# A change to a kernel

A Trainium2 kernel in raw Bass. Each change is traced through the code before it is run; then its result is given, and at the end why.

## The inputs

From the reference program:

~~~python
kernel_name = 'mk_conv_preact_d4_conv_nchw384_r2_eb9fee'
~~~

The reference program's inputs, by name, type and shape:

~~~text
x: float32 [2, 192, 64, 64]
L0_conv_w_qkv: float32 [576, 192]
L0_conv_w_dw3: float32 [576, 1, 3, 3]
L0_conv_w_dw5: float32 [576, 1, 5, 5]
L0_conv_w_dw7: float32 [576, 1, 7, 7]
L0_conv_w_pconv: float32 [576, 1728]
L0_conv_w_proj: float32 [192, 192]
L0_conv_temperature: float32 [8, 1, 1]
L0_conv_attn_scales: float32 [3]
L1_conv_w_qkv: float32 [576, 192]
L2_conv_W_proj: float32 [416, 192]
L2_conv_b_proj: float32 [416]
L2_conv_A_log: float32 [192, 16]
L2_conv_D: float32 [192]
L2_conv_dt_bias: float32 [192]
L2_conv_W_out: float32 [192, 192]
L2_conv_b_out: float32 [192]
L3_conv_w: float32 [192, 1, 7, 7]
L3_conv_b: float32 [192]
~~~

## The kernel

This version passes the check below. Parts that the changes do not touch are left out, as marked.

~~~python
import concourse.bass as bass
from concourse import mybir
from contextlib import ExitStack
F32 = mybir.dt.float32
BF16 = mybir.dt.bfloat16
F16 = mybir.dt.float16
ALU = mybir.AluOpType
ACT = mybir.ActivationFunctionType
AX = mybir.AxisListType.X
B, C, H, W = 2, 192, 64, 64
HW = H * W
HC = C // 2
QKV = 3 * C
HD = 24
HH = HC // HD
EPS_GN = 1e-5
BH = 2 * B
NT = 3
KS = [3, 5, 7]
PHASES = 32
BLOCKS = 128
TAPROWS = 56
YS = 3
# ... lines 24 to 32 stand in the diff
NK = 14
NBLK = B * PHASES
N_STATE = 16
CH = 1024
POOL_STATES = [2, 6, 10, 14]
VECTOR_STATES = [n for n in range(N_STATE) if n not in POOL_STATES]
class Arena:
    def __init__(self, mem, size):
        self.mem, self.size, self.at = mem, size, 0
    def take(self, *dims):
        n = 1
        for d in dims:
            n *= d
        v = self.mem[:, self.at:self.at + n]
        self.at += n
        assert self.at <= self.size, (self.at, self.size)
        if len(dims) == 2:
            v = v.rearrange("p (a b) -> p a b", a=dims[0])
        if len(dims) == 3:
            v = v.rearrange("p (a b c) -> p a b c", a=dims[0], b=dims[1])
        return v
    def take16(self, *dims, dt=BF16):
        n = 1
        for d in dims:
            n *= d
        v = self.mem[:, self.at:self.at + n // 2].bitcast(dt)
        self.at += n // 2
        assert self.at <= self.size
        if len(dims) == 2:
            v = v.rearrange("p (a b) -> p a b", a=dims[0])
        if len(dims) == 3:
            v = v.rearrange("p (a b c) -> p a b c", a=dims[0], b=dims[1])
        return v
# ... lines 66 to 69 left out
def linear(nc, out, wa, wc, o0, t, src, n0, n):
    last = None
    if t < 2:
        lo = 64 * t
        nc.tensor.matmul(out, wa[:, o0:o0 + 128], src[:, t, n0:n0 + n], start=True, stop=False)
        return nc.tensor.matmul(out, wc[lo:lo + 64, o0:o0 + 128], src[lo:lo + 64, 2, n0:n0 + n], start=False, stop=True)
    for b in range(B):
        lo = 64 * b
        nc.tensor.matmul(out[lo:lo + 64], wa[:, o0 + 128:o0 + 192], src[:, b, n0:n0 + n], start=True, stop=False)
    for b in range(B):
        lo = 64 * b
        last = nc.tensor.matmul(out[lo:lo + 64], wc[lo:lo + 64, o0 + 128:o0 + 192], src[lo:lo + 64, 2, n0:n0 + n],
                                start=False, stop=True)
    return last
def build(nc, inp, out):
    with ExitStack() as ctx:
        SIZE = 53100
        mem = ctx.enter_context(nc.sbuf_tensor("mem", [128, SIZE], F32))
        ps = ctx.enter_context(nc.psum_tensor("ps", [128, 8, 512], F32))
        n_sem = [0]
        def sem(name):
            n_sem[0] += 1
            return ctx.enter_context(nc.semaphore(f"{name}_{n_sem[0]}"))
        sem.norm_steps = [0]
        sem.product = [sem(n) for n in ("product_weights_high_part", "product_weights_low_part", "product_x_high_part",
                                        "product_x_low_part", "product_in_psum", "product_added")]
        sem.product_uses = [0, 0]
        sem.attention = [sem(n) for n in ("attn_consts", "attn_chain", "attn_square_sums", "attn_roots", "attn_k_diagonal",
                                          "attn_k_broadcast", "attn_centred", "attn_exp")]
        sem.attention_steps = [0]
        sem.norm = ([sem("norm_x_loaded") for _ in range(NT)], sem("norm_consts"), sem("norm_moments"),
                    sem("norm_vector_chain"), sem("norm_averaged"), sem("norm_rooted"), sem("norm_var_ready"),
# ... lines 102 to 108 stand in the diff
        x2 = dram("x_after_1", [B, C, HW])
        xin = inp["x"].rearrange("b c h w -> b c (h w)")
        xout = out.rearrange("b c h w -> b c (h w)")
        ar = Arena(mem, SIZE)
        ident = ar.take(128)
        gacc = ar.take(BH, 3 * HC)
        attn_w = ar.take(BH, HC)
        stats = ar.take(NT * 8, 6)
        keep = ar.at
        def fresh():
# ... lines 119 to 125 stand in the diff
        vt = mem[:, early.at - NT * HW:early.at].bitcast(F16).rearrange("p (a t n) -> p a t n", a=2, t=NT)
        early = (early.take(HH), early.take(2), early.take(3), early.take(HD, HD), early.take(HD), early.take(2, C),
                 early.take16(128, dt=F16))
        layer0_pointwise(nc, sem, fresh(), ps, inp, d_dram, gacc, vpx, early, ident)
        ar = fresh()
        xt = ar.take(NT, HW)
        keep = ar.at
        layer0_attention(nc, sem, fresh(), ps, inp, vpx, vt, early, ident, gacc, attn_w, xin, xt, stats)
        x2_stored = layer1(nc, sem, fresh(), ps, inp, xt, x2, ident, gacc, attn_w, stats)
        layer2(nc, sem, fresh(), ps, inp, xt, x2, x2_stored, ident, stats)
        layer3(nc, sem, fresh(), ps, inp, xt, xout, planes_d, conv_d, stats)
def group_norm(nc, sem, ar, ps, inp, layer, ident, xt, x_dram=None, dst=None, phased=None, apply=True,
               more_sp=None, more_pool=None, ready_stats=None):
    gm = ar.take(2 * 192)
    stats = ar.take(NT * 8, 6)
    mv = ar.take(NT, 2)
    sq = ar.take(NT, 1)
    gst = ar.take(NT, 2)
    var = ar.take(NT)
# ... lines 145 to 150 left out
    before = sem.norm_steps[0]
    steps = (NT * 8 if ready_stats is None else 0) + NT + 1 + 4 + 7
    sem.norm_steps[0] = before + steps
    stats = stats if ready_stats is None else ready_stats
    dst = xt if dst is None else dst
# ... lines 156 to 159 left out
    with nc.Block() as block:
        @block.sync
        def _(sp):
            if x_dram is not None:
                for t in range(NT):
                    for p0, b, c0, n in pieces(t):
                        sp.dma_start(xt[p0:p0 + n, t, :], x_dram[b, c0:c0 + n, :]).then_inc(loaded[t], 16)
            if L == 0:
                sp.dma_start(ident, inp["ident"]).then_inc(consts, 16)
# ... lines 169 to 176 left out
        def _(dve):
# ... lines 178 to 182 left out
            for t in range(NT):
                if x_dram is not None:
                    dve.wait_ge(loaded[t], 16 * len(pieces(t)))
                for k in range(8 if ready_stats is None else 0):
                    last = nc.vector.bn_stats(stats[:, t * 8 + k, :], xt[:, t, 512 * k:512 * k + 512])
                    last.then_inc(chain, 1)
# ... lines 189 to 217 left out
            elif apply:
                nc.vector.tensor_scalar(dst[:, 0], xt[:, 0], rs[:, 0:1], nb[:, 0:1], ALU.mult, ALU.add).then_inc(normed[0], 1)
                nc.vector.tensor_scalar(dst[:, 1], xt[:, 1], rs[:, 1:2], nb[:, 1:2], ALU.mult, ALU.add).then_inc(normed[1], 1)
        @block.tensor
        def _(pe):
            pe.wait_ge(consts, 16 * (L + 2))
            pe.wait_ge(stat_done, L + 1)
            for t in range(NT):
                last = linear(nc, ps[:, t, 0:2], gm[:, 0:192], gm[:, 192:384], 0, t, mv, 0, 2)
            last.then_inc(averaged, 1)
        @block.scalar
        def _(act):
            act.wait_ge(ready, L + 1)
            nc.scalar.activation(sd, var, ACT.Sqrt).then_inc(rooted, 1)
            act.wait_ge(chain, before + steps)
            if phased is not None:
                for r in range(4):
                    o, x = by_phase(2, r)
                    nc.scalar.activation(o, x, ACT.Identity, bias=nb[:, 2:3], scale=rs[:, 2:3]).then_inc(normed[2], 1)
            elif apply:
# ... lines 238 to 244 stand in the diff
    group_norm(nc, sem, ar, ps, inp, 0, ident, raw, x_dram=xin, phased=xn)
    ar.at = at
# ... lines 247 to 253 stand in the diff
    wh = [ar.take16(2 * WB + MD, dt=F16) for _ in range(2)]
    stg = [ar.take16(2 * BP, 4 * BLOCKS, dt=F16) for _ in range(NSTG)]
    pw = xn.rearrange("p t n -> p (t n)")[:, 0:NK * QKV].bitcast(F16).rearrange("p (a k n) -> p a k n", a=2, k=NK)
    pw32 = xn.rearrange("p t n -> p (t n)")[:, NK * QKV:NK * QKV + NK // 2 * QKV].rearrange("p (k n) -> p k n", n=QKV)
    PW_AT = 28
    base_loaded = sem("l0_base_weights")
    pw_in = sem("l0_pconv_weights_loaded")
# ... lines 261 to 269 stand in the diff
    base_stored = [sem("l0_base_stored") for _ in range(NSTB)]
    w_loaded = [sem("l0_taps_loaded") for _ in range(NTB)]
    w_hi = sem("l0_taps_high_part")
    w_lo = sem("l0_taps_low_part")
    win_loaded = [sem("l0_window_loaded") for _ in range(NWIN)]
    dw_sum = sem("l0_depthwise_in_psum")
    dw_hi = sem("l0_depthwise_high_part")
    dw_lo = sem("l0_depthwise_low_part")
    d_stored = [sem("l0_depthwise_stored") for _ in range(NSTG)]
    def width(m):
        return 64 if m == 4 else 128
    def base_steps(n):
        m, k = n // BP, n % BP
        if m + 1 < NM and k < 4:
            return [(m + 1, 2 * k), (m + 1, 2 * k + 1)]
        return []
    def base_before(n, k):
# ... lines 287 to 297 stand in the diff
        return (w32[n % NTB].rearrange("p (c s) -> p c s", s=TAPS0)[0:64 + TAPROWS, :, 0:MD],
                [wh[n % 2][0:64 + TAPROWS, a * WB:a * WB + WB].rearrange("p (c s) -> p c s", s=YS * MD)[:, :, 2 * MD:3 * MD] for a in range(2)])
    def edge_taps(n, q):
        size, pitch = 8 * (q + 1), MD + PHASES - 8 * (q + 1)
        at = MD + 16 * (0, 1, 3)[q]
        src = w32[n % NTB].rearrange("p (c s) -> p c s", s=TAPS0)[0:64 + TAPROWS, :, at:at + 2 * size]
        dst = [wh[n % 2][0:64 + TAPROWS, a * WB + PHASES * q:a * WB + PHASES * q + WB].rearrange("p (c s) -> p c s", s=YS * MD)
               [:, :, 0:2 * pitch].rearrange("p c (o s) -> p c o s", o=2)[:, :, :, 0:size] for a in range(2)]
        return src.rearrange("p c (o s) -> p c o s", o=2), dst
    NTAP = 4
    def dw_banks(u):
        return 2 + 2 * (u % 3)
    def stg_part(n, k, a):
        return stg[n % NSTG][0:MD, :, 256 * a:256 * a + 256].rearrange("p (t q) n -> p t q n", t=2)[:, :, 2 * k:2 * k + 2]
    def dw_psum(u):
        return ps[0:MD, dw_banks(u):dw_banks(u) + 2, :].rearrange("p t (q n) -> p t q n", q=2)
    with nc.Block() as block:
        @block.sync
        def _(sp):
            def load_taps(n):
                for t in range(2):
                    sp.dma_start(w32[n % NTB][64 * t:64 * t + TAPROWS], inp["wd"][TAPROWS * t:TAPROWS * (t + 1), n * BP * TAPS0:(n + 1) * BP * TAPS0]
                                 ).then_inc(w_loaded[n % NTB], 16)
            def store_base(m, g):
                j = 8 * m + g
# ... lines 323 to 343 stand in the diff
                    sp.dma_start(d_dram[:, QKV * k + 2 * BP * n:QKV * k + 2 * BP * (n + 1)], stg[n % NSTG][PHASES * k:PHASES * (k + 1)]
                                 ).then_inc(d_stored[n % NSTG], 16)
            sp.dma_start(w, inp["wbase"]).then_inc(base_loaded, 16)
            sp.wait_ge(taps_cleared, NTB)
            for n in range(NTB):
# ... lines 349 to 357 stand in the diff
            for n in range(NBATCH):
                if n >= 1:
                    store_out(n - 1)
                if n + 2 < NBATCH:
                    if n >= 1:
                        sp.wait_ge(dw_sum, UPB * n)
                    if (n + 2) % BP == 0:
                        wait_stored((n + 2) // BP)
                    load_windows(n + 2)
                if n + NTB < NBATCH:
                    sp.wait_ge(w_lo, NTAP * (n + 1))
                    sp.wait_ge(w_hi, NTAP * (n + 1))
# ... lines 370 to 376 stand in the diff
                        if h:
                            sp.wait_ge(pw_lo, 1)
                        sp.dma_start(pw32, inp["pw"][:, NK // 2 * h:NK // 2 * (h + 1)]).then_inc(pw_in, 16)
            store_out(NBATCH - 1)
            for k in range(NSTG):
                sp.wait_ge(d_stored[k], 48 * (NBATCH // NSTG))
        @block.tensor
        def _(pe):
            def base(m, g):
                if m:
                    pe.wait_ge(base_lo, 2 * (8 * m + g))
                elif g >= 3:
                    pe.wait_ge(base_lo, 2 * (g - 2))
                c0, x = 128 * m, slice(512 * g, 512 * g + 512)
                for b in range(B):
                    nc.tensor.matmul(base_psum(m, g, b), w[:, 0, c0:c0 + width(m)], xn[:, b, x], start=True, stop=False)
                for b in range(B):
                    p = slice(64 * b, 64 * b + 64)
                    nc.tensor.matmul(base_psum(m, g, b), w[p, 1, c0:c0 + width(m)], xn[p, 2, x], start=False, stop=True).then_inc(base_sum, 1)
            def unit(n, k):
                u = UPB * n + k
                if u >= 3:
                    pe.wait_ge(dw_lo, u - 2)
                for pair in (2 * k, 2 * k + 1):
                    for o in (1, 0, 2):
                        lo, hi = 8 * (o == 0), BLOCKS - 8 * (o == 2)
# ... lines 403 to 413 stand in the diff
            for g in range(8):
                base(0, g)
            for n in range(NBATCH):
                for k in range(UPB):
# ... lines 418 to 424 stand in the diff
        @block.scalar
# ... lines 426 to 437 stand in the diff
                    act.wait_ge(dw_sum, UPB * (n - 1))
                else:
                    act.wait_ge(taps_cleared, NTB + 2 * (n + 1))
                src, dst = dense_taps(n)
                nc.scalar.copy(dst[0], src).then_inc(w_hi, 1)
                for q in range(3):
                    src, dst = edge_taps(n, q)
                    nc.scalar.copy(dst[0], src).then_inc(w_hi, 1)
            def unit(n, k):
                u = UPB * n + k
                act.wait_ge(dw_sum, u + 1)
                if k == 0 and n >= NSTG:
                    act.wait_ge(d_stored[n % NSTG], 48 * (n // NSTG))
                nc.scalar.copy(stg_part(n, k, 0), dw_psum(u)).then_inc(dw_hi, 1)
            taps(0)
            for g in range(8):
                base(0, g)
            for n in range(NBATCH):
                for k in range(UPB):
                    for m, g in base_before(n, k):
                        base(m, g)
                    unit(n, k)
                    if k == 1 and n + 1 < NBATCH:
                        taps(n + 1)
                if n in (PW_AT + 1, PW_AT + 4):
                    h = (n - PW_AT) // 3
                    act.wait_ge(pw_in, 16 * (h + 1))
# ... lines 465 to 481 stand in the diff
                nc.gpsimd.tensor_tensor(dst[1], src, dst[0], ALU.subtract).then_inc(w_lo, 1)
# ... lines 483 to 504 stand in the diff
                dve.wait_ge(dw_hi, u + 1)
                nc.vector.tensor_tensor(stg_part(n, k, 1), dw_psum(u), stg_part(n, k, 0), ALU.subtract).then_inc(dw_lo, 1)
            for k in range(NTB):
                nc.vector.memset(w32[k][32:64], 0.0).then_inc(taps_cleared, 1)
            for k in range(2):
                for a in range(2):
                    nc.vector.memset(wh[k][:, a * WB:a * WB + WB + MD * a].bitcast(F32), 0.0).then_inc(taps_cleared, 1)
            for g in range(8):
                base(0, g)
            for n in range(NBATCH):
                for k in range(UPB):
                    for m, g in base_before(n, k):
                        base(m, g)
                    unit(n, k)
                if n in (PW_AT + 2, PW_AT + 5):
                    h = (n - PW_AT) // 3
                    dve.wait_ge(pw_hi, h + 1)
                    half = slice(NK // 2 * h, NK // 2 * (h + 1))
                    nc.vector.tensor_tensor(pw[:, 1, half], pw32, pw[:, 0, half], ALU.subtract).then_inc(pw_lo, 1)
def layer0_pointwise(nc, sem, ar, ps, inp, d_dram, gacc, vpx, early, ident):
    NSLOT = 3
    pw = ar.take16(2, NK, QKV, dt=F16)
    dbuf = ar.take16(NSLOT, NK * 1024, dt=F16)
# ... lines 528 to 534 left out
    NJ = PHASES // 2
    HALF = QKV // 2
# ... lines 537 to 540 left out
    sem.loads = [(d_loaded[k % NSLOT][k // NSLOT], 48 * ((NJ - 1 - k % NSLOT) // NSLOT + 1)) for k in range(2 * NSLOT)]
# ... lines 542 to 547 left out
    sem.wproj = sem("l0_wproj_loaded")
# ... lines 549 to 551 left out
    with nc.Block() as block:
        @block.sync
        def _(sp):
            for j in range(NJ):
                if j >= NSLOT:
                    sp.wait_ge(acc_done, 4 * (j - NSLOT + 1))
                for f in range(2):
                    src, dst = d_dram[2 * j + f], dbuf[:, j % NSLOT, :, 512 * f:512 * f + 512]
                    sp.dma_start(dst[:, 0:NK - 1], src[0:128 * (NK - 1)].rearrange("(k p) n -> p k n", p=128)).then_inc(d_loaded[j % NSLOT][f], 16)
                    for h in range(2):
                        sp.dma_start(dst[64 * h:64 * h + 64, NK - 1], src[128 * (NK - 1):3 * QKV]).then_inc(d_loaded[j % NSLOT][f], 16)
# ... lines 563 to 570 left out
        def _(pe):
# ... lines 572 to 584 left out
            def gram(i):
# ... lines 586 to 588 left out
                for h in range(2):
                    ins = nc.tensor.matmul(ps[0:HC, 4 + b, HC * h:HC * h + HC], x[:, h * HC:(h + 1) * HC], x[:, C + h * HC:C + (h + 1) * HC],
                                           start=(f == 0 and h == 0), stop=(f == PHASES - 1), skip_group_check=True)
# ... lines 592 to 601 left out
            for b in range(B):
                for x in range(2):
                    for h in range(2):
                        c0 = C * x + HC * h
                        ins = nc.tensor.matmul(ps[0:HC, 6, 4 * x + 2 * b + h:4 * x + 2 * b + h + 1], sqsum[:, b, c0:c0 + HC], ones,
# ... lines 607 to 625 left out
        def _(act):
            nc.scalar.copy(ident16, ident)
            for i in range(NBLK):
# ... lines 629 to 633 left out
                nc.scalar.copy(qkv[:, i % 2, 0:HALF], ps[:, bank, 0:HALF])
                nc.scalar.copy(qkv[:, i % 2, HALF:2 * C], ps[:, bank + 1, 0:2 * C - HALF])
                main, rest = v_parts(i)
                nc.scalar.copy(main[:, 0], ps[:, bank + 1, 2 * C - HALF:2 * C - HALF + 128])
                nc.scalar.copy(rest[:, 0], ps[:, bank + 1, 2 * C - HALF + 128:HALF]).then_inc(qkv_out, 1)
            act.wait_ge(gram_sum, NBLK)
            nc.scalar.copy(gacc[0:HC, :, HC:2 * HC].rearrange("p (b h) c -> p b h c", b=B),
                           ps[0:HC, 4:6, 0:2 * HC].rearrange("p b (h c) -> p b h c", h=2))
            act.wait_ge(norm_sum, 1)
            nc.scalar.copy(gacc[0:HC, 0, 0:2 * BH], ps[0:HC, 6, 0:2 * BH])
def layer0_attention(nc, sem, ar, ps, inp, vpx, vt, early, ident, gacc, attn_w, xin, xt, stats):
    x_loaded = sem("l0_x_loaded")
    bm, temp, scl, tri, order, wp, ident16 = early
    attention(nc, sem, ar, ps, inp, ident, gacc, attn_w, 0, (bm, temp, scl, tri, order), (xt, xin, x_loaded), (vpx, vt, ident16))
    mm = ar.take(3 * C)
    m_sum = sem("l0_m_in_psum")
    with nc.Block() as block:
# ... lines 651 to 660 left out
        def _(act):
            act.wait_ge(m_sum, 1)
            nc.scalar.copy(mm.rearrange("p (b c) -> p b c", b=3), ps[:, 0:3, 0:C])
# ... lines 664 to 668 left out
def attention(nc, sem, ar, ps, inp, ident, gacc, attn_w, layer, constants, load=None, turn=None):
# ... lines 670 to 692 left out
    ar.at = at
# ... lines 694 to 697 left out
    with nc.Block() as block:
        @block.sync
        def _(sp):
            if load is not None:
                for t in range(NT):
                    for p0, b, c0, n in pieces(t):
                        sp.dma_start(load[0][p0:p0 + n, t, :], load[1][b, c0:c0 + n, :]).then_inc(load[2], 16)
        @block.tensor
        def _(pe):
            def turned(i):
                f0, t = 4 * (i // NT), i % NT
                if i >= NT:
                    pe.wait_ge(v_out, i - NT + 1)
                for a in range(2):
                    for q in range(4):
                        ins = nc.tensor.matmul(ps[:, 2 + 2 * t + a, 128 * q:128 * q + 128], vpx[:, a, f0 + q, t], ident16,
# ... lines 714 to 720 left out
            for i in range(NT, NT * PHASES // 4 if layer == 0 else NT):
                turned(i)
        @block.scalar
        def _(act):
            def out_of_psum(i):
                act.wait_ge(v_sum, i + 1)
                g, t = i // NT, i % NT
                nc.scalar.copy(vt[:, :, t, 512 * g:512 * g + 512], ps[:, 2 + 2 * t:4 + 2 * t, :]).then_inc(v_out, 1)
# ... lines 729 to 734 left out
            for i in range(3 * NT, NT * PHASES // 4 if layer == 0 else 3 * NT):
                out_of_psum(i)
        @block.vector
        def _(dve):
# ... lines 739 to 746 left out
            idb = bc(ident[P_, 0:HC].unsqueeze(1), [HC, BH, HC])
            if layer == 0:
                step(V.tensor_copy(ssq[P_].rearrange("p x b -> p (x b)"), gacc[P_, 0, 0:2 * BH]))
            for x, lo in ((0, 0), (1, 2 * HC)) if layer else ():
                step(V.tensor_tensor(tmp[P_], gacc[P_, :, lo:lo + HC], idb, ALU.mult))
# ... lines 752 to 758 left out
            step(V.tensor_tensor(sc[P_], gacc[P_, :, HC:2 * HC], ps[P_, 0, 0:BH * HC].rearrange("p (a c) -> p a c", a=BH), ALU.mult))
# ... lines 760 to 779 left out
            for k, top in enumerate(parts):
# ... lines 781 to 789 left out
                dst = wsum if k == 0 else em
                step(V.tensor_tensor(dst[P_], em[P_], bc(se[P_].unsqueeze(2), [HC, BH, HD]), ALU.mult))
# ... lines 792 to 797 left out
def product_block(nc, sem, ar, ps, tag, src, w, ia, ic, xt, stats, x_from=None, x_to=None, x_wait=None, bias=None,
# ... lines 799 to 801 left out
    w16 = [ar.take16(w.free_size(), dt=F16) for _ in range(2)]
    if parts is None:
        x16 = [ar.take16(2 * NT, 512, dt=F16).rearrange("p (s t) n -> p s t n", s=2) for _ in range(2)]
# ... lines 805 to 809 left out
    sem.product_uses[0] = use + 1
    sem.product_uses[1] = splits + (parts is None)
# ... lines 812 to 817 left out
    def operand(xa, t, k):
        return x16[k % 2][:, xa, t] if parts is None else parts[xa][:, t, 512 * k:512 * k + 512]
# ... lines 820 to 822 left out
    with nc.Block() as program:
        @program.sync
        def _(sp):
            if x_from is not None:
                sp.wait_ge(x_wait[0], x_wait[1])
            for h in range(4):
                s = slice(1024 * h, 1024 * h + 1024)
                if x_from is not None:
                    if h >= 2:
                        sp.wait_ge(added, q0 + 2 * NT * (h - 1))
                    for t in range(NT):
                        for p0, b, c0, n in pieces(t):
                            sp.dma_start(xr[p0:p0 + n, h % 2, t], x_from[b, c0:c0 + n, s]).then_inc(loaded[h % 2], 16)
                elif x_to is not None:
                    sp.wait_ge(added, q0 + 2 * NT * (h + 1))
                    for t in range(NT):
                        for p0, b, c0, n in pieces(t):
                            sp.dma_start(x_to[b, c0:c0 + n, s], xt[p0:p0 + n, t, s]).then_inc(stored, 16)
        @program.tensor
        def _(pe):
# ... lines 843 to 845 left out
            for k in range(NK):
# ... lines 847 to 855 left out
                for t in range(2):
                    for n, (a, xa) in enumerate(PASSES):
                        nc.tensor.matmul(out[t], w16[a][:, ia[t]:ia[t] + 128], operand(xa, t, k), start=(n == 0), stop=False)
                for n, (a, xa) in enumerate(PASSES):
                    for t in range(2):
                        p = slice(64 * t, 64 * t + 64)
                        ins = nc.tensor.matmul(out[t], w16[a][p, ic:ic + 128], operand(xa, 2, k)[p], start=False, stop=(n == 2))
# ... lines 863 to 865 left out
                for n, (a, xa) in enumerate(PASSES):
                    for b in range(B):
                        nc.tensor.matmul(out[64 * b:64 * b + 64], w16[a][:, ia[b] + 128:ia[b] + C], operand(xa, b, k), start=(n == 0), stop=False)
                for n, (a, xa) in enumerate(PASSES):
                    for b in range(B):
                        p = slice(64 * b, 64 * b + 64)
                        ins = nc.tensor.matmul(out[p], w16[a][p, ic + 128:ic + C], operand(xa, 2, k)[p], start=False, stop=(n == 2))
                ins.then_inc(summed, 1)
        @program.scalar
        def _(act):
            def high(k):
                if k >= 2:
                    act.wait_ge(summed, q0 + NT * (k - 1))
                nc.scalar.copy(x16[k % 2][:, 0], src[:, :, 512 * k:512 * k + 512]).then_inc(x_hi, 1)
# ... lines 880 to 895 left out
        def _(pool):
            for k in range(NK if parts is None else 0):
                pool.wait_ge(x_hi, k0 + k + 1)
                nc.gpsimd.tensor_tensor(x16[k % 2][:, 1], src[:, :, 512 * k:512 * k + 512], x16[k % 2][:, 0], ALU.subtract).then_inc(x_lo, 1)
# ... lines 900 to 925 left out
def layer1(nc, sem, ar, ps, inp, xt_, x2, ident, gacc, attn_w, stats):
    xn = ar.take(NT, HW)
    at = ar.at
    group_norm(nc, sem, ar, ps, inp, 1, ident, xt_, dst=xn, ready_stats=stats)
    ar.at = at
# ... lines 931 to 950 left out
    with nc.Block() as block:
# ... lines 952 to 958 left out
        def _(pe):
            for k in range(NB + 1):
                if k < NB:
                    if k >= 2:
                        pe.wait_ge(tout, k - 1)
                    for m, t in enumerate(SRC):
                        ins = nc.tensor.transpose(ps[:, k % 2, 128 * m:128 * m + 128], xn[:, t, 128 * k:128 * k + 128], ident)
# ... lines 966 to 978 left out
            for b in range(B):
                for rb, _, c0, n in parts(b):
                    for kb in range(2):
                        kn = 64 if kb else 128
                        ins = nc.tensor.matmul(ps[0:n, 4 + 2 * b + rb, 0:2 * C], xx[0:kn, 2 * b + kb, c0:c0 + n],
# ... lines 984 to 1002 left out
        def _(act):
            for k in range(NB):
                act.wait_ge(tsum, k + 1)
                nc.scalar.copy(xt[:, k % 2, :], ps[:, k % 2, 0:2 * C]).then_inc(tout, 1)
            act.wait_ge(xxsum, 1)
            nc.scalar.copy(xx.rearrange("p (b r) c -> p b r c", b=B)[:, :, 0, :],
                           ps[:, 2, 0:2 * C].rearrange("p (b c) -> p b c", b=B)).then_inc(xxout, 1)
            nc.scalar.copy(xx.rearrange("p (b r) c -> p b r c", b=B)[0:64, :, 1, :],
                           ps[0:64, 3, 0:2 * C].rearrange("p (b c) -> p b c", b=B)).then_inc(xxout, 1)
            act.wait_ge(tts, 1)
            nc.scalar.copy(tt.rearrange("p (b r) c -> p b r c", b=B)[:, :, 0, :],
                           ps[:, 4:8, 0:2 * C].rearrange("p (b r) c -> p b r c", b=B)[:, :, 0, :])
            nc.scalar.copy(tt.rearrange("p (b r) c -> p b r c", b=B)[0:64, :, 1, :],
                           ps[0:64, 4:8, 0:2 * C].rearrange("p (b r) c -> p b r c", b=B)[:, :, 1, :]).then_inc(tto, 1)
            act.wait_ge(gsum, 1)
            nc.scalar.copy(gacc[0:HC, :, 0:2 * HC], ps[0:HC, 0:4, 0:2 * HC])
            nc.scalar.copy(gacc[0:HC, :, 2 * HC:3 * HC], ps[0:HC, 4:8, 0:HC])
    ar.at = at + 2 * 2 * C + B * 2 * C + 2 * 2 * C + B * 2 * 2 * C + 2 * C + HH
    attention(nc, sem, ar, ps, inp, ident, gacc, attn_w, 1, (bm1,))
# ... lines 1022 to 1029 left out
    with nc.Block() as block:
        @block.tensor
        def _(pe):
            for bh in range(BH):
                ins = nc.tensor.transpose(ps[0:HC, 0, bh * HC:(bh + 1) * HC], attn_w[0:HC, bh, :], ident[0:HC, 0:HC])
# ... lines 1035 to 1044 left out
        def _(act):
            act.wait_ge(a_sum, 1)
            nc.scalar.copy(awt[0:HC], ps[0:HC, 0, 0:BH * HC].rearrange("p (a c) -> p a c", a=BH)).then_inc(a_out, 1)
            act.wait_ge(m_sum, 1)
            nc.scalar.copy(ma, ps[:, 1:3, 0:C])
            for b in range(B):
                nc.scalar.copy(mc[64 * b:64 * b + 64], ps[64 * b:64 * b + 64, 3 + b, 0:C]).then_inc(m_out, 1)
    return product_block(nc, sem, ar, ps, "l1", xn, mm, (0, C), 2 * C, xt_, stats, x_to=x2)
def layer2(nc, sem, ar, ps, inp, xt, x2, x2_stored, ident, stats):
# ... lines 1054 to 1062 left out
    b3 = ar.take16(HW)
    hs = ar.take(N_STATE)
    bc_d = nc.dram_tensor("l2_bc", [B, 2 * N_STATE, HW], F32).ap()
# ... lines 1066 to 1070 left out
    ar.at = at
    w16 = [ar.take16(2, NPR, dt=F16) for _ in range(2)]
    x16 = [ar.take16(2 * NT, 512, dt=F16).rearrange("p (s t) n -> p s t n", s=2) for _ in range(2)]
    assert ar.at <= ring_at
    ar.at = ring_at
# ... lines 1076 to 1082 left out
    ar.at = at
# ... lines 1084 to 1086 left out
    def load_weights(sp):
        sp.dma_start(stage[0:96], inp["sel2"]).then_inc(sel_loaded, 16)
        for dst, src in ((wst[:, 0], inp["w2a"]), (wst[:, 1], inp["w2c"]), (woa, inp["wo2a"]), (woc, inp["wo2c"]),
                          (cols[:, 0:15], inp["cols2"]), (na, inp["alog2"]), (bias_s, inp["bcbias2"])):
            sp.dma_start(dst, src).then_inc(loaded, 16)
# ... lines 1092 to 1096 left out
    group_norm(nc, sem, norm_at, ps, inp, 2, ident, xt, more_sp=load_weights, more_pool=convert_selector, ready_stats=stats)
# ... lines 1098 to 1129 left out
    with nc.Block() as block:
# ... lines 1131 to 1147 left out
        def _(pe):
# ... lines 1149 to 1159 left out
            for k in range(NK2):
# ... lines 1161 to 1163 left out
                def by_image(i, c0):
                    out = bank(i)
                    for n, (a, xa) in enumerate(PASSES):
                        for b in range(B):
                            nc.tensor.matmul(out[64 * b:64 * b + 64], w16[a][:, 0, c0:c0 + 64], x[:, xa, b], start=(n == 0), stop=False)
                    for n, (a, xa) in enumerate(PASSES):
                        for b in range(B):
                            p = slice(64 * b, 64 * b + 64)
                            ins = nc.tensor.matmul(out[p], w16[a][p, 1, c0:c0 + 64], x[p, xa, 2], start=False, stop=(n == 2))
                    ins.then_inc(summed, 1)
                def two_tiles(i, c0):
                    for t in range(2):
                        for n, (a, xa) in enumerate(PASSES):
                            nc.tensor.matmul(bank(i + t), w16[a][:, 0, c0:c0 + 128], x[:, xa, t], start=(n == 0), stop=False)
                    for n, (a, xa) in enumerate(PASSES):
                        for t in range(2):
                            p = slice(64 * t, 64 * t + 64)
                            ins = nc.tensor.matmul(bank(i + t), w16[a][p, 1, c0:c0 + 128], x[p, xa, 2], start=False, stop=(n == 2))
# ... lines 1182 to 1198 left out
        def _(act):
            def high(k):
                if k >= 2:
                    act.wait_ge(summed, NOUT * (k - 1))
                nc.scalar.copy(x16[k % 2][:, 0], xn[:, :, 512 * k:512 * k + 512]).then_inc(x_hi, 1)
            def out(k, i, dst, bias):
                act.wait_ge(summed, NOUT * k + i + 1)
                nc.scalar.activation(dst[:, 512 * k:512 * k + 512], ps[:, (NOUT * k + i) % 8, :], ACT.Identity, bias=bias, scale=1.0 / WSCALE
# ... lines 1207 to 1266 left out
    ar.at = ring_at
# ... lines 1268 to 1287 left out
    py = ps[:, 6:8, :]
# ... lines 1289 to 1292 left out
    def vector_count(t, j, n):
        return len(VECTOR_STATES) * (j + NCH * t) + VECTOR_STATES.index(n) + 1
    def pool_count(t, j, n):
        return len(POOL_STATES) * (j + NCH * t) + POOL_STATES.index(n) + 1
# ... lines 1297 to 1300 left out
    def pool_slot(n):
        return POOL_STATES.index(n) % 2
    with nc.Block() as block:
        @block.sync
        def _(sp):
            def spread(dst, row, t, j, done):
                for h in range(2):
                    b = t if t < 2 else h
                    sp.dma_start(dst[64 * h:64 * h + 64], bc_d[b, row, j * CH:j * CH + CH].partition_broadcast(64)).then_inc(done, 16)
# ... lines 1310 to 1323 left out
        def _(pe):
# ... lines 1325 to 1330 left out
            def accumulate(t, j, n):
# ... lines 1332 to 1334 left out
                for a in range(2):
                    ins = nc.tensor.matmul(py[:, a, :], ident, hh[:, n % 4, 512 * a:512 * a + 512],
# ... lines 1337 to 1353 left out
        def _(act):
            def keep_state(t, j, n):
                act.wait_ge(scan_done, count(t, j, n) + 3)
                nc.scalar.copy(hs[:, n:n + 1], hh[:, n % 4, CH - 1:CH]).then_inc(carried, 1)
# ... lines 1358 to 1362 left out
            def chunk(t, j, first=False, last=False):
                for n in range(N):
# ... lines 1365 to 1385 left out
                    if last and t + 1 < NT:
# ... lines 1387 to 1394 left out
            for t in range(NT):
# ... lines 1396 to 1402 left out
                chunk(t, NCH - 1, last=True)
# ... lines 1404 to 1419 left out
        def _(dve):
# ... lines 1421 to 1446 left out
            def chunk(t, j, first=False, last=False):
                for n in range(N):
# ... lines 1449 to 1453 left out
                    if n == 1 and not first:
                        add_y(t, j, halves(y[:, t, bass.ds((j - 1) * CH, CH)]), 2 * t + 1 + last)
# ... lines 1456 to 1460 left out
                    if last and t + 1 < NT:
# ... lines 1462 to 1466 left out
            for t in range(NT):
# ... lines 1468 to 1472 left out
                chunk(t, NCH - 1, last=True)
            add_y(NT - 1, NCH, halves(y[:, NT - 1, HW - CH:HW]), 2 * NT)
    ar.at = at
    bo = cols[:, 0:15].rearrange("p (t k) -> p t k", t=NT)[:, :, 4]
    product_block(nc, sem, ar, ps, "l2", y, wo, (0, 0), C, xt, stats, x_from=x2, x_wait=x2_stored, bias=bo)
def layer3(nc, sem, ar, ps, inp, xt, xout, planes_d, conv_d, stats):
# ... lines 1479 to 1482 left out
    M3 = PHASES
    WC = BP * YS * M3
    pl = ar.take16(2, TAPROWS * 2 * PLANE, dt=F16)
    cv = pl.rearrange("p a n -> p (a n)").bitcast(F32)[:, 0:NT * HW].rearrange("p (t n) -> p t n", t=NT)
    pl = pl.rearrange("p a (c r h n) -> p a c r h n", r=4, h=2, n=PLANE)
    wh = ar.take16(2, NB3 * WC, dt=F16)
    at = ar.at
    win = ar.take16(NW, BP, PITCH, dt=F16)
    end = ar.at
    ar.at = at
    w32 = [ar.take(3 * WC) for _ in range(2)]
    ar.at = max(ar.at, end)
# ... lines 1495 to 1526 left out
    def grid(v):
        return v.rearrange("p c r h (y x) -> p (c r h) y x", x=8)[:, :, 1:17]
    def flat(v):
        return v.rearrange("p f (y x) -> p f y x", x=8)
    def taps_of(n, q, o, t, a):
        c0 = (n * BP + q) * YS * M3 + o * M3
        return wh[64 * t:64 * t + TAPROWS, a, c0:c0 + M3]
    def bank(n):
        return 2 * (n % 4)
    def load_taps(sp, i):
        sp.dma_start(w32[i % 2][0:64 + TAPROWS], inp["wd3"][:, 3 * WC * i:3 * WC * (i + 1)]).then_inc(tap_in[i % 2], 16)
# ... lines 1538 to 1541 left out
    with nc.Block() as block:
        @block.sync
        def _(sp):
            sp.dma_start(bias, inp["b3"]).then_inc(bias_in, 16)
            for t in range(NT):
# ... lines 1547 to 1551 left out
                for p0, b, c0, n in pieces(t):
                    sp.dma_start(planes_d[b, c0:c0 + n].rearrange("c f n -> c (f n)"),
# ... lines 1554 to 1558 left out
            for n in range(NB3):
# ... lines 1560 to 1563 left out
                for t in range(2):
                    for b in range(B):
                        c0 = CB * n + BP * t
                        sp.dma_start(win[64 * t:64 * t + TAPROWS, n % NW, :, 2 * PLANE * b:2 * PLANE * b + 2 * PLANE],
                                     planes_d[b, c0:c0 + BP].rearrange("c f n -> f c n")).then_inc(win_in[n % NW], 16)
# ... lines 1569 to 1571 left out
            for t in range(NT):
# ... lines 1573 to 1575 left out
                for p0, b, c0, n in pieces(t):
                    sp.dma_start(cv[p0:p0 + n, t], conv_d[b, c0:c0 + n]).then_inc(conv_in[t], 16)
            for t in range(NT):
                for h in range(2):
                    s = slice(HW // 2 * h, HW // 2 * (h + 1))
                    sp.wait_ge(added, 8 * t + 4 * h + 4)
                    for p0, b, c0, n in pieces(t):
                        sp.dma_start(xout[b, c0:c0 + n, s], xt[p0:p0 + n, t, s]).then_inc(out_stored, 16)
            sp.wait_ge(out_stored, 128)
        @block.tensor
        def _(pe):
            for n in range(NB3):
# ... lines 1588 to 1593 left out
                for h in range(2):
                    for o in range(YS):
                        for i, (a, xa) in enumerate(((0, 0), (1, 0), (0, 1))):
                            for j in range(4):
                                for t in range(2):
                                    x = win[64 * t:64 * t + TAPROWS, n % NW, 4 * h + j].rearrange("p (b h n) -> p b h n", b=B, h=2)
                                    out = ps[M3 * j:M3 * j + M3, bank(n) + t, 256 * h:256 * h + 256].rearrange("p (b n) -> p b n", b=B)
                                    ins = nc.tensor.matmul(out, taps_of(n, 4 * h + j, o, t, a), x[:, :, xa, 8 * o:8 * o + 128],
# ... lines 1602 to 1605 left out
        def _(act):
# ... lines 1607 to 1612 left out
            def taps(i):
                act.wait_ge(tap_in[i % 2], 16 * (i // 2 + 1))
                nc.scalar.copy(wh[0:64 + TAPROWS, 0, 3 * WC * i:3 * WC * (i + 1)], w32[i % 2][0:64 + TAPROWS]).then_inc(tap_hi, 1)
            def shift_right(t):
                k = t % 2
                act.wait_ge(x_lo, 4 * (t + 1))
                nc.scalar.copy(grid(pl[:, k, 8:11])[:, :, :, 1:8], grid(pl[:, k, 5:8])[:, :, :, 0:7]).then_inc(shifted, 1)
# ... lines 1620 to 1626 left out
            for n in range(NB3):
# ... lines 1628 to 1630 left out
                nc.scalar.copy(stg[:, n % NSTG, :].rearrange("p (t n) -> p t n", t=2), ps[:, bank(n):bank(n) + 2, :]).then_inc(conv_out, 1)
                act.wait_ge(conv_out, n + 1)
                for b in range(B):
                    dst = conv_d[b, CB * n:CB * n + CB].rearrange("(g j) (f n) -> (j f) g n", j=4, f=M3)
                    act.dma_start(dst, stg[:, n % NSTG, :].rearrange("p (g b n) -> p g b n", g=4, b=B)[:, :, b]).then_inc(conv_stored[n % NSTG], 16)
        @block.gpsimd
        def _(pool):
            def taps(i):
                pool.wait_ge(tap_hi, i + 1)
                s = slice(3 * WC * i, 3 * WC * (i + 1))
                q = slice(0, 64 + TAPROWS)
                nc.gpsimd.tensor_tensor(wh[q, 1, s], w32[i % 2][q], wh[q, 0, s], ALU.subtract).then_inc(tap_lo, 1)
# ... lines 1643 to 1645 left out
        def _(dve):
# ... lines 1647 to 1661 left out
            for t in range(NT):
# ... lines 1663 to 1671 left out
                V.tensor_copy(grid(pl[:, k, 11:14])[:, :, :, 0:7], grid(pl[:, k, 0:3])[:, :, :, 1:8]).then_inc(shifted, 1)
# ... lines 1673 to 1687 left out
def layouts(v):
    import numpy as np
    f = np.float32
    o = {"x": v["x"], "ident": np.eye(128, dtype=f)}
# ... lines 1692 to 1700 left out
    wd = np.zeros((2, TAPROWS, QKV // 2, TAPS0), f)
    place = {(1, q, ro): 32 * q + 8 * ro for q in range(3) for ro in range(4)}
    for q in range(3):
        for m in range(q + 1):
            place[0, q, m] = MD + 16 * (0, 1, 3)[q] + 8 * m
            place[2, q, 3 - q + m] = MD + 16 * (0, 1, 3)[q] + 8 * (q + 1) + 8 * m
    rows = [(0, p, r) for p in range(8) for r in range(4)]
    rows += [(-1, p, r) for p in (5, 6, 7) for r in range(4)] + [(1, p, r) for p in (0, 1, 2) for r in range(4)]
    for n, (s, p, r) in enumerate(rows):
        for o_, q, po, ro in np.ndindex(YS, 3, 8, 4):
            dy, dx, k = 4 * (o_ - 1) + r - ro, 8 * s + p - po, KS[q] // 2
            if max(abs(dy), abs(dx)) <= k:
                for t in range(2):
                    wd[t, n, :, place[o_, q, ro] + po] = dws[q].reshape(-1, 2, BP, *dws[q].shape[1:])[:, t, :, dy + k, dx + k].reshape(-1)
    o["wd"] = wd.reshape(2 * TAPROWS, QKV // 2 * TAPS0)
    pT = v["L0_conv_w_pconv"].T
    pT = np.concatenate([pT, pT[-64:]], 0)
    o["pw"] = pT.reshape(NK, 128, QKV).transpose(1, 0, 2)
# ... lines 1719 to 1743 left out
    w3 = v["L3_conv_w"][:, 0].reshape(C // (2 * BP), 2, BP, 7, 7)
    wd3 = np.zeros((64 + TAPROWS, C // (2 * BP), BP, YS, PHASES), f)
# ... lines 1746 to 1751 left out
    o["wd3"] = wd3.reshape(64 + TAPROWS, C // 2 * YS * PHASES)
    o["b3"] = packed_vec(v["L3_conv_b"])
    return o
def kernel(**inputs):
# ... lines 1756 to 1760 left out
    for name, a in layouts({k: np.asarray(a) for k, a in inputs.items()}).items():
        a = np.ascontiguousarray(a)
        arrays[f"in_{name}"] = a
        aps[name] = nc.dram_tensor(f"in_{name}", a.shape, mybir.dt.from_np(a.dtype), kind="ExternalInput").ap()
    res = nc.dram_tensor("out_0", (B, C, H, W), F32, kind="ExternalOutput").ap()
# ... lines 1766 to 1768 left out
~~~

## The check

Each version is built for the chip and then run in the instruction-level simulator with its race detector on. The run must end, and the outputs must be finite and agree with the reference within bounds. A version can fail by a data race, a semaphore race, a deadlock, NaN or inf, wrong values, a read of memory that it has not written, or a refusal by the build. The simulator fills memory that was never written with NaN and refuses most reads of bytes that still belong to an earlier tile. The race detector takes semaphore waits and drains, with what follows from them, as order. Queue order serves between TensorE's matmuls and transposes, except in the row-tile case below; on another engine it does not order a compute instruction's write after an earlier compute instruction's read, whatever the distance. It also counts as data races, when nothing orders them, two engines on one PSUM bank and 32-partition quadrant, reads included; two matmuls from different row tiles of one tiling mode into one bank and quadrant; and two Pool instructions in which different Q7 cores both read or both write the same 16 partitions, the cores being counted from each operand's start partition. A wait on an engine's compute instruction covers its earlier compute instructions. Most reads of SBUF or PSUM bytes last written under another tensor's name are refused, padding included.

## Change 1, to the kernel above

~~~diff
--- before.py
+++ after.py
@@ -24,9 +24,9 @@
 MD = 3 * PHASES
 PLANE = 18 * 8
 PITCH = 4 * PLANE
-PITCH0 = 4 * BLOCKS
+PLANE0 = 16 * 9
+PITCH0 = 4 * PLANE0
 TAPS0 = 2 * MD
-SHIFTED = [0, 1, 2, 5, 6, 7]
 BP = 8
 UPB = BP // 2
 NBATCH = QKV // (2 * BP)
@@ -102,7 +102,8 @@
                     [sem("norm_tile_done") for _ in range(NT)])
         def dram(name, shape):
             return nc.dram_tensor(name, shape, F32).ap()
-        base_d = nc.dram_tensor("base_phases", [TAPROWS, QKV, PITCH0], F16).ap()
+        base_flat = nc.dram_tensor("base_phases", [PHASES * QKV * PITCH0], F16).ap()
+        base_d = base_flat.rearrange("(f c n) -> f c n", f=PHASES, c=QKV)
         d_dram = nc.dram_tensor("depthwise_out", [PHASES, 3 * QKV, 4 * BLOCKS], F16).ap()
         planes_d = nc.dram_tensor("l3_planes", [B, C, TAPROWS, 2 * PLANE], F16).ap()
         conv_d = dram("l3_conv", [B, C, HW])
@@ -119,7 +120,7 @@
             a = Arena(mem, SIZE)
             a.at = keep
             return a
-        layer0_depthwise(nc, sem, fresh(), ps, inp, xin, ident, base_d, d_dram, gacc)
+        layer0_depthwise(nc, sem, fresh(), ps, inp, xin, ident, base_d, base_flat, d_dram, gacc)
         vpx = mem[:, SIZE - NT * HW:SIZE].bitcast(F16).rearrange("p (a f t c) -> p a f t c", a=2, f=PHASES, t=NT)
         early = Arena(mem, SIZE - NT * HW)
         early.at = early.size - 1400
@@ -238,7 +239,7 @@
                 nc.scalar.activation(dst[:, 2], xt[:, 2], ACT.Identity, bias=nb[:, 2:3],
                                      scale=rs[:, 2:3]).then_inc(normed[2], 1)
     return rs, nb
-def layer0_depthwise(nc, sem, ar, ps, inp, xin, ident, base_d, d_dram, spare):
+def layer0_depthwise(nc, sem, ar, ps, inp, xin, ident, base_d, base_flat, d_dram, spare):
     xn = ar.take(NT, HW)
     at = ar.at
     raw = ar.take(NT, HW)
@@ -247,7 +248,6 @@
     NM, NSTB, NWIN, NSTG, NTB = 5, 4, 3, 3, 3
     w = spare.rearrange("p a c -> p (a c)").rearrange("p (a c) -> p a c", a=2)
     stb = ar.take16(NSTB, 4, PITCH0, dt=F16)
-    ext = ar.take16(len(SHIFTED), 4, PITCH0, dt=F16)
     win = ar.take16(NWIN, BP, PITCH0, dt=F16)
     WB = BP * YS * MD
     w32 = [ar.take(BP * TAPS0) for _ in range(NTB)]
@@ -261,9 +261,7 @@
     pw_hi = sem("l0_pconv_weights_high")
     pw_lo = sem("l0_pconv_weights_low")
     taps_cleared = sem("l0_taps_cleared")
-    ext_cleared = sem("l0_shifted_cleared")
-    ext_done = sem("l0_base_shifted")
-    ext_stored = [sem("l0_shifted_stored") for _ in SHIFTED]
+    pads_cleared = sem("l0_base_pads_cleared")
     base_sum = sem("l0_base_in_psum")
     base_hi = sem("l0_base_high_part")
     base_lo = sem("l0_base_low_part")
@@ -287,11 +285,8 @@
         steps = base_steps(n)
         return steps[k // 2:k // 2 + 1] if k % 2 == 0 else []
     def stb_part(m, g, a, b):
-        return stb[0:width(m), (8 * m + g) % NSTB, :, BLOCKS * (2 * a + b):BLOCKS * (2 * a + b) + BLOCKS]
-    def shifts_to(m, g):
-        return len(SHIFTED) * m + sum(q <= g for q in SHIFTED)
-    def grid(v):
-        return v.rearrange("p r (h y x) -> p (r h) y x", h=4, x=8)
+        plane = stb[0:width(m), (8 * m + g) % NSTB, :, PLANE0 * (2 * a + b):PLANE0 * (2 * a + b) + PLANE0]
+        return plane.rearrange("p r (y x) -> p r y x", x=9)[:, :, :, 1:9]
     def base_psum(m, g, b):
         return ps[0:width(m), (2 * (g % 3) if m == 0 else 0) + b, :]
     def dense_taps(n):
@@ -323,21 +318,15 @@
                 sp.wait_ge(base_lo, 2 * j + 2)
                 sp.dma_start(base_d[4 * g:4 * g + 4, 128 * m:128 * m + width(m)].rearrange("r c n -> c r n"),
                              stb[0:width(m), j % NSTB]).then_inc(base_stored[j % NSTB], 16)
-            def store_shifted(m, g):
-                if g in SHIFTED:
-                    row = 32 + 4 * (g - 5) if g >= 5 else 44 + 4 * g
-                    sp.wait_ge(ext_done, shifts_to(m, g))
-                    sp.dma_start(base_d[row:row + 4, 128 * m:128 * m + width(m)].rearrange("r c n -> c r n"),
-                                 ext[0:width(m), SHIFTED.index(g)]).then_inc(ext_stored[SHIFTED.index(g)], 16)
             def wait_stored(m):
                 for slot in range(NSTB):
                     sp.wait_ge(base_stored[slot], 32 * (m + 1))
-                for slot in range(len(SHIFTED)):
-                    sp.wait_ge(ext_stored[slot], 16 * (m + 1))
             def load_windows(n):
                 slot, c0 = n % NWIN, 2 * BP * n
                 for t in range(2):
-                    sp.dma_start(win[64 * t:64 * t + TAPROWS, slot], base_d[:, c0 + BP * t:c0 + BP * t + BP]).then_inc(win_loaded[slot], 16)
+                    for row, f0, nf, shift in ((0, 0, 32, 0), (32, 20, 12, -1), (44, 0, 12, 1)):
+                        src = base_flat[f0 * QKV * PITCH0 + shift:(f0 + nf) * QKV * PITCH0 + shift].rearrange("(f c n) -> f c n", f=nf, c=QKV)
+                        sp.dma_start(win[64 * t + row:64 * t + row + nf, slot], src[:, c0 + BP * t:c0 + BP * t + BP]).then_inc(win_loaded[slot], 16)
             def store_out(n):
                 sp.wait_ge(dw_lo, UPB * (n + 1))
                 for k in range(3):
@@ -349,9 +338,6 @@
                 load_taps(n)
             for g in range(8):
                 store_base(0, g)
-                if g:
-                    store_shifted(0, g - 1)
-            store_shifted(0, 7)
             wait_stored(0)
             for n in range(2):
                 load_windows(n)
@@ -370,7 +356,6 @@
                     load_taps(n + NTB)
                 for m, g in base_steps(n):
                     store_base(m, g)
-                    store_shifted(m, g)
                 for h in range(2):
                     if n == PW_AT + 3 * h:
                         sp.wait_ge(base_sum, 2 * 8 * NM)
@@ -403,11 +388,11 @@
                         for i, (a, xa) in enumerate(((0, 0), (1, 0), (0, 1))):
                             for t in range(2):
                                 p = slice(64 * t, 64 * t + TAPROWS)
-                                x = win[p, n % NWIN, pair, 2 * BLOCKS * xa:2 * BLOCKS * xa + 2 * BLOCKS]
-                                x = x.rearrange("p (b n) -> p b n", b=B)[:, :, lo + 8 * (o - 1):hi + 8 * (o - 1)]
+                                x = win[p, n % NWIN, pair, 2 * PLANE0 * xa:2 * PLANE0 * xa + 2 * PLANE0]
+                                x = x.rearrange("p (b y x) -> p b y x", b=B, x=9)[:, :, lo // 8 + o - 1:hi // 8 + o - 1, 1:9]
                                 out = ps[0:MD, dw_banks(u) + t, 256 * (pair % 2):256 * (pair % 2) + 256]
                                 c0 = a * WB + YS * MD * pair + MD * (0, 2, 1)[o]
-                                ins = nc.tensor.matmul(out.rearrange("p (b n) -> p b n", b=B)[:, :, lo:hi], wh[n % 2][p, c0:c0 + MD], x,
+                                ins = nc.tensor.matmul(out.rearrange("p (b y x) -> p b y x", b=B, x=8)[:, :, lo // 8:hi // 8], wh[n % 2][p, c0:c0 + MD], x,
                                                        start=(o == 1 and i == 0), stop=(o == 2 and i == 2), skip_group_check=True)
                 ins.then_inc(dw_sum, 1)
             pe.wait_ge(base_loaded, 16)
@@ -418,7 +403,7 @@
                     for m, g in base_before(n, k):
                         base(m, g)
                     if k == 0:
-                        pe.wait_ge(win_loaded[n % NWIN], 32 * (n // NWIN + 1))
+                        pe.wait_ge(win_loaded[n % NWIN], 96 * (n // NWIN + 1))
                         pe.wait_ge(w_hi, NTAP * (n + 1))
                         pe.wait_ge(w_lo, NTAP * (n + 1))
                     unit(n, k)
@@ -426,12 +411,13 @@
         def _(act):
             def base(m, g):
                 j = 8 * m + g
+                if j == 0:
+                    act.wait_ge(pads_cleared, 1)
                 for b in range(B):
                     act.wait_ge(base_sum, 2 * j + b + 1)
                     if b == 0 and j >= NSTB:
                         act.wait_ge(base_stored[j % NSTB], 16 * (j // NSTB))
-                        act.wait_ge(ext_done, shifts_to((j - NSTB) // 8, (j - NSTB) % 8))
-                    nc.scalar.copy(stb_part(m, g, 0, b), base_psum(m, g, b).rearrange("p (r n) -> p r n", r=4)).then_inc(base_hi, 1)
+                    nc.scalar.copy(stb_part(m, g, 0, b), base_psum(m, g, b).rearrange("p (r y x) -> p r y x", r=4, x=8)).then_inc(base_hi, 1)
             def taps(n):
                 act.wait_ge(w_loaded[n % NTB], 32 * (n // NTB + 1))
                 if n >= 2:
@@ -465,17 +451,6 @@
                     nc.scalar.copy(pw[:, 0, NK // 2 * h:NK // 2 * (h + 1)], pw32).then_inc(pw_hi, 1)
         @block.gpsimd
         def _(pool):
-            def shift(m, g):
-                if g in SHIFTED:
-                    pool.wait_ge(base_lo, 2 * (8 * m + g) + 2)
-                    if m:
-                        pool.wait_ge(ext_stored[SHIFTED.index(g)], 16 * m)
-                    src, dst = grid(stb[0:width(m), (8 * m + g) % NSTB]), grid(ext[0:width(m), SHIFTED.index(g)])
-                    if g >= 5:
-                        src, dst = src[:, :, :, 0:7], dst[:, :, :, 1:8]
-                    else:
-                        src, dst = src[:, :, :, 1:8], dst[:, :, :, 0:7]
-                    nc.gpsimd.tensor_copy(dst, src).then_inc(ext_done, 1)
             def split_taps(n):
                 pool.wait_ge(w_hi, NTAP * (n + 1))
                 src, dst = dense_taps(n)
@@ -483,22 +458,17 @@
                 for q in range(3):
                     src, dst = edge_taps(n, q)
                     nc.gpsimd.tensor_tensor(dst[1], src, dst[0], ALU.subtract).then_inc(w_lo, 1)
-            nc.gpsimd.memset(ext.rearrange("p s r n -> p (s r n)").bitcast(F32), 0.0).then_inc(ext_cleared, 1)
+            nc.gpsimd.memset(stb.rearrange("p s r n -> p (s r n)").bitcast(F32), 0.0).then_inc(pads_cleared, 1)
             split_taps(0)
-            pool.wait_ge(ext_cleared, 1)
-            for g in range(8):
-                shift(0, g)
             for n in range(NBATCH):
                 if n + 1 < NBATCH:
                     split_taps(n + 1)
-                for m, g in base_steps(n):
-                    shift(m, g)
         @block.vector
         def _(dve):
             def base(m, g):
                 for b in range(B):
                     dve.wait_ge(base_hi, 2 * (8 * m + g) + b + 1)
-                    nc.vector.tensor_tensor(stb_part(m, g, 1, b), base_psum(m, g, b).rearrange("p (r n) -> p r n", r=4),
+                    nc.vector.tensor_tensor(stb_part(m, g, 1, b), base_psum(m, g, b).rearrange("p (r y x) -> p r y x", r=4, x=8),
                                             stb_part(m, g, 0, b), ALU.subtract).then_inc(base_lo, 1)
             def unit(n, k):
                 u = UPB * n + k
~~~

### Trace

1. The diff in order.
   - Constants: `PLANE0 = 16 * 9` = 144 and `PITCH0 = 4 * PLANE0` = 576 (was 512). `SHIFTED` goes.
   - DRAM: `base_phases` becomes flat, 32*576*576 fp16, with view `base_d` [32, 576, 576]. The flat AP is passed on.
   - SBUF: `ext` goes; `stb` and `win` widen.
   - Semaphores: the `ext_*` ones go, `pads_cleared` arrives.
   - `stb_part` writes columns 1:9 of 9-wide rows.
   - SP: shifted stores and their waits go. `load_windows` makes three DMAs per `t`, two at flat shift -1 and +1.
   - PE: window operand 9 wide, output view, wait of 96.
   - ACT: wait on `pads_cleared`, the wait on `ext_done` goes; new PSUM view.
   - Pool: shifts go, the memset clears `stb`. DVE: new PSUM view.

2. Space. `stb` goes from 4096 to 4608 words, `win` from 6144 to 6912, and `ext` returns 4*6*512/2 = 6144. The net is 4864 words fewer, so the arena assertion is not approached.

3. Are the pads written before a store reads them? Pool clears all of `stb` and increments `pads_cleared`. ACT waits for 1 at j = 0 before its first copy. DVE follows `base_hi`, and SP's store follows `base_lo` >= 2j+2, so the memset precedes every store. Later uses touch only `[:, :, :, 1:9]`, so x = 0 stays zero in all four slots.

4. Shapes. A `stb` plane is 4 rows of 144 = 16*9; the slice is [p, 4, 16, 8] with steps 576, 9, 1. The PSUM view `p (r y x)` is 4*16*8 = 512, which matches. DVE's subtraction has one PSUM input, and three free dims fit the 3-D patterns that the Trainium skill gives for tensor_tensor. The PE operand has b step 144, y step 9, x step 1. For o = 0, lo = 8 gives input y 0:15 to output y 1:16; o = 2 gives 1:16 to 0:15; o = 1 gives 0:16. These equal the former shifts of 8 columns. The largest N is 256, inside one bank.

5. Removed waits. `ext_done` protected `stb` from overwriting while Pool read it; Pool no longer reads `stb`. The wait `base_stored[j % NSTB] >= 16 * (j // NSTB)` still protects the store's read: j = 4 waits 16, j = 12 waits 48. `wait_stored(m)` asks 32(m+1) per slot: eight stores over four slots are two each, so the count agrees.

6. Window semaphore. Six DMAs give 96, and the PE waits `96 * (n // NWIN + 1)`. For n = 0 that is 96, n = 3 gives 192, n = 35 gives 1152. Slot reuse: load n+2 follows `dw_sum >= UPB * n`, so batch n-1, the slot's last reader, has ended and so has its load. No mixed completions can meet one wait.

7. Mapping. Row 32 takes f 20..31 with shift -1: `win[i] = base[i-1]`, so x = 1 receives the zero pad and x = 2..8 receive the old x-1 values. Row 44 takes f 0..11 with shift +1, so x = 8 receives the next row's pad. The old groups were g 5..7 to the right and g 0..2 to the left. They agree.

8. Shift +1 at a channel's end: window element 575 is x = 8 of the last row, which the matmul does read. It comes from element 0 of channel c+1. For n = 7, t = 1, channel 127 needs channel 128, which belongs to m = 1, although `wait_stored(1)` comes only before load 8. Is that a race? The phases are f 0..11, so j = 8, 9, 10. Load 7 is issued at loop n = 5. SP passed store (1,4) to (1,6) at n = 2 and 3, waiting for `base_lo` of j = 12..14. Those follow ACT's `base_stored` waits of 48 on slots 0, 1 and 2, which cover j = 8..10. The order is transitive and closes this. Loads 15, 23 and 31 behave likewise: for m = 4, j = 36..38 wait 144, covering 32..34. At channel 575 the next element is phase f+1, channel 0, stored long before; f = 11 goes to 12, in bounds.

9. Shift -1 at a channel's start: element 0 comes from the last element of channel c-1. For n = 8 this is channel 127, already stored. For n = 0, t = 0, c = 0 the slice starts at `20 * QKV * PITCH0 - 1`. For each f in 20..31 the first source element is `base_d[f-1, 575, 575]`, phases 19..30. Who wrote it? Channel 575 lies in m = 4 (channels 512..575), whose steps are in `base_steps(24)` to `base_steps(27)`. Before load 0 only m = 0, channels 0..127, has been stored, and `wait_stored(0)` covers only that. So twelve fp16 elements of a DRAM tensor are read before any write, on every schedule. No statement initialises `base_phases`.

10. Does the value matter downstream? It lands at `win[32..43, 0, 0, 0]`: plane 0, y = 0, x = 0. The PE takes `1:9`, so the arithmetic never meets it and output values stay finite and right. The later write of channel 575 is ordered after the read: `win_loaded`, then PE, then `dw_sum`, then SP at n >= 1. So neither a race nor wrong values follow. The DMA itself, however, reads memory never written, which the check names as a failure; the fill there is NaN.

11. Remaining Pool neighbours: the `stb` memset and `split_taps` touch different buffers; taps loads and clears are unchanged. A DMA start at an odd fp16 element is element-aligned, which the Trainium skill's SBUF page requires, and DMA partition starts 32, 44, 96 and 108 are plain dim-0 slices.

12. Weighing. Arithmetic, ordering, counts and space hold; the riskiest read for ordering, channel 128 at load 7, is closed by ACT's `base_stored` waits. What stands is load 0's shifted source reaching twelve unwritten DRAM elements, certain in the first batch. The forecast is a refusal as an unwritten read; a pass remains possible if a dead element copied by DMA is let through.

Verdict before the run: it reads memory that it has not written, or goes out of bounds (chance of passing: 42 in 100).

### Result

The version produced NaN or inf.

~~~text
NonfiniteError: base_phases has 12 nan elements, 0.021701388888888888%
~~~

## Trying a fix

Step 9 found it. The 12 NaN elements of `base_phases` are `base_d[19..30, 575, 575]`. They make 0.0217% of 12 * 8 * 576 = 55296, the source of the shift -1 load at n = 0, t = 0. The dead element at x = 0 of row y = 0 must not be fetched.

~~~diff
--- before.py
+++ after.py
@@ -327,5 +327,7 @@
                     for row, f0, nf, shift in ((0, 0, 32, 0), (32, 20, 12, -1), (44, 0, 12, 1)):
                         src = base_flat[f0 * QKV * PITCH0 + shift:(f0 + nf) * QKV * PITCH0 + shift].rearrange("(f c n) -> f c n", f=nf, c=QKV)
-                        sp.dma_start(win[64 * t + row:64 * t + row + nf, slot], src[:, c0 + BP * t:c0 + BP * t + BP]).then_inc(win_loaded[slot], 16)
+                        lo = 1 if shift < 0 else 0
+                        sp.dma_start(win[64 * t + row:64 * t + row + nf, slot, :, lo:PITCH0],
+                                     src[:, c0 + BP * t:c0 + BP * t + BP, lo:PITCH0]).then_inc(win_loaded[slot], 16)
             def store_out(n):
                 sp.wait_ge(dw_lo, UPB * (n + 1))
~~~

With `lo` = 1 the shift -1 load reads elements 0 to 574 of each channel, all stored before load 0. Window element 0 on rows 32 to 43 is left unfilled by this load, but the PE reads only `1:9`. Six DMAs still give 96. The shift +1 load keeps its reach into the next channel, which its last x = 8 needs and which step 8 orders. The remaining risk is a hidden fault in that load, so a pass is likely. Chance of passing: 85 in 100.

The patched version passed the check.

The pass confirms that the unwritten source elements were the fault and that window element 0 of each channel may stay unfilled on the rows of the shift -1 load. Those are rows 32 to 43 for `t` = 0 and also rows 96 to 107 for `t` = 1; the rows of the shift +1 load are still filled whole. It does not test the shift +1 load's ordering apart from the rest, and the patched version was not run on a chip. The patch cures the read by leaving it out. The stored pads, both shifted loads and the count of 96 stay; only the single contiguous run per row of the shift -1 load is given up.

## Why change 1 failed

The rule is the check's NaN fill met by a DMA source: every element that a DMA fetches must have been written, whether or not arithmetic uses it later.

The passing kernel had no shifted load. Pool shifted into `ext` in SBUF, SP stored the result, and the windows were read at whole channels that `wait_stored` covered.

By the code, a chip would only copy stray bytes: they land at column 0 of plane 0, and the PE takes `1:9`. Checker only (not run on a chip).

The trace in hindsight. Step 9 decided it, and its count of elements is the message's. The check reports the read as NaN in `base_phases`, where step 12 expected "a refusal as an unwritten read". Recounted and holding: the 4864 words saved, the 96 per window slot and 1152 at n = 35, and the waits of 48 and 144 in step 8. The doubt in step 12, whether a dead element copied by DMA is let through, is settled: it is not. The patched version still reads channel 128 at load 7, and its pass agrees with step 8's ordering. No second fault showed.

To carry over. When a DMA source is shifted by an element over a flat DRAM tensor, find who wrote the element beyond each block's edge before the load that fetches it; the checker objects even if no arithmetic uses it.
